# Graph attention layer followed by a top-two mixture-of-experts feed-forward network

A Trainium2 kernel in raw Bass, and a series of changes to it. Each change is traced through the code, then its result is given.

The kernel handles 8192 tokens as 16 groups of 512 in a software pipeline: in step `t` the engines work on groups `t` to `t - 4` for normalisation, attention scores, the second normalisation, routing and the scatter of rows to expert slots. The vector engine normalises and scores, the tensor engine transposes and multiplies into eight PSUM banks, and the scalar engine copies most results out and applies exponentials. A second phase loops over blocks of 512 expert rows, splits operands into high and low halves, reuses the same banks as `ps_h`, `ps_x`, `ps_y` and `ps_yt`, and scatters weighted rows back to DRAM. Semaphores that count finished work order the engines' reuse of buffers and banks.

## The inputs

The reference program's inputs, by name, type and shape:

~~~text
x: float32 [128, 64, 128]
adj: int32 [64, 64]
L0_gnn_W: float32 [128, 128]
L0_gnn_a: float32 [256, 1]
L0_ffn_Wg: float32 [8, 128]
L0_ffn_bg: float32 [8]
L0_ffn_W1: float32 [8, 512, 128]
L0_ffn_b1: float32 [8, 512]
L0_ffn_W2: float32 [8, 128, 512]
L0_ffn_b2: float32 [8, 128]
~~~

## The kernel

This version passes the check below. Parts that the changes do not touch are left out, as marked.

~~~python
import concourse.bass as bass
from concourse import mybir
from contextlib import ExitStack
F32 = mybir.dt.float32
F32R = mybir.dt.float32r
BF16 = mybir.dt.bfloat16
I32 = mybir.dt.int32
U32 = mybir.dt.uint32
ALU = mybir.AluOpType
ACT = mybir.ActivationFunctionType
AX = mybir.AxisListType.X
P = 128
NODES = 64
TOKENS = 128 * NODES
D = 128
H = 512
E = 8
SUB = 4
GROUP = SUB * P
GROUPS = TOKENS // GROUP
HC = H // P
WEIGHT, ID = D, D + 1
ROW = D + 2
CAP = TOKENS + GROUP
EPS = 1e-5
SLOPE = 0.2
BATCHES = [slice(0, 1), slice(1, 4), slice(4, 8), slice(8, 12), slice(12, GROUPS)]
BATCH = 4
FULL = TOKENS // GROUP
BUFS = 4
QUADS = 7
POOL_SUMS = 4
FILL_STEP, FILL_NORM, FILL_TABLE = 3, 8, 21
EARLY_SUMS = 6
STAGES = 5
MASKED = -1e30
META = 4
FIRST = 1
C_IDENT = 0
C_BEFORE = C_IDENT + P
C_EXPERT = C_BEFORE + P
C_BASE = C_EXPERT + 2 * SUB * E
C_TOKEN = C_BASE + SUB * E
C_PAD = C_TOKEN + 2 * SUB
C_FULL = C_PAD + SUB
C_END = C_FULL + FULL
def shape_constants(np):
    c = np.zeros((P, C_END), np.float32)
    c[:, C_IDENT:C_IDENT + P] = np.eye(P)
    c[:, C_BEFORE:C_BEFORE + P] = np.triu(np.ones((P, P)), 1)
    c[:, C_EXPERT:C_BASE] = np.tile(np.arange(E), 2 * SUB)
    c[:, C_BASE:C_TOKEN] = np.tile(np.arange(E) * CAP, SUB)
    for k in range(2):
        c[:, C_TOKEN + k * SUB:C_TOKEN + (k + 1) * SUB] = (np.arange(P)[:, None] * SUB + np.arange(SUB)[None, :]
                                                           + k * TOKENS - GROUP)
    c[:, C_PAD:C_FULL] = 2 * TOKENS + np.arange(P)[:, None] * SUB + np.arange(SUB)[None, :]
    c[:, C_FULL:C_END] = GROUP * (np.arange(FULL) + 1)
    return c
def gnn_moe_kernel(nc, x, adj, w, wt, a, wg_t, bg, w1_t, b1_t, w2_t, b2_t, consts, out):
    ctx = ExitStack()
    with ctx:
        def sb(name, shape, dt=F32):
            return ctx.enter_context(nc.sbuf_tensor(name, shape, dt))
        def sem(name):
            return ctx.enter_context(nc.semaphore(name))
        slots = nc.dram_tensor("expert_slots", [E * CAP, ROW], F32, kind="Internal").ap()
        moe_rows = nc.dram_tensor("moe_rows", [2 * TOKENS + GROUP, D], F32, kind="Internal").ap()
        moe_groups = moe_rows[0:2 * TOKENS, :].rearrange("(k g p s) d -> k g p (s d)", k=2, s=SUB, p=P)
        x_groups = x.rearrange("(g s p) d -> g p s d", s=SUB, p=P)
        out_groups = out.rearrange("(g s p) d -> g p s d", s=SUB, p=P)
        cst = sb("cst", [P, C_END])
        ident = cst[:, C_IDENT:C_IDENT + P]
        expert_no = cst[:, C_EXPERT:C_BASE].rearrange("p (k s e) -> p k s e", k=2, s=SUB)
        ident_b = sb("ident_b", [P, P], BF16)
        before_b = sb("before_b", [P, P], BF16)
        ones_b = sb("ones_b", [P, P], BF16)
        log_v = sb("log_v", [P, BATCH, SUB])
        root = sb("root", [P, BATCH, SUB])
        square = sb("square", [P, BATCH, SUB])
        act_scratch = sb("act_scratch", [P, 1])
        pool_scratch = sb("pool_scratch", [P, 1])
        w_sb = sb("w_sb", [P, D])
        wt_sb = sb("wt_sb", [P, D])
        a_sb = sb("a_sb", [P, 2])
        a_rep = sb("a_rep", [P, 2, P])
        w_a = sb("w_a", [P, 2, P])
        adj_i = sb("adj_i", [P, P], I32)
        mask_b = sb("mask_b", [P, SUB, P], BF16)
        wg_sb = sb("wg_sb", [P, E])
        bg_sb = sb("bg_sb", [P, E])
        b1_sb = sb("b1_sb", [P, E, HC])
        b2_sb = sb("b2_sb", [P, E])
        w1_raw = sb("w1_raw", [P, E, H])
# ... lines 94 to 99 left out
        x_all = sb("x_all", [P, GROUPS, SUB, D])
        bn1 = sb("bn1", [P, BATCH, SUB, 6])
        mv1 = sb("mv1", [P, GROUPS, SUB, 2])
        var1 = sb("var1", [P, GROUPS, SUB])
# ... lines 104 to 123 left out
        hrelu = sb("hrelu", [P, SUB, D])
        hexp = sb("hexp", [P, SUB, D])
        u = sb("u", [P, SUB, D])
        xr = sb("xr", [P, SUB, D])
        xn2 = [sb(f"xn2_{q}", [P, SUB, D]) for q in range(2)]
        rows = [sb(f"rows{q}", [P, 2, SUB, ROW]) for q in range(2)]
        xn2_t = sb("xn2_t", [P, GROUP])
        logit = sb("logit", [P, SUB, E])
        top = sb("top", [P, SUB, 8])
        top_i = sb("top_i", [P, SUB, 8], U32)
        gap = sb("gap", [P, SUB])
        gap_e = sb("gap_e", [P, SUB])
        gap_1 = sb("gap_1", [P, SUB])
        top_f = sb("top_f", [P, 2, SUB])
        above = sb("above", [P, SUB])
        chosen = sb("chosen", [P, 2, SUB, E])
        chosen_b = sb("chosen_b", [P, SUB, E], BF16)
        base = sb("base", [P, SUB, E])
        rank = sb("rank", [P, SUB, E])
        slot_p = sb("slot_p", [P, 2, SUB, E])
        slot_i = [sb(f"slot_i{q}", [P, 2 * SUB], I32) for q in range(2)]
        token_f = sb("token_f", [P, 2, SUB])
        count_f = sb("count_f", [P, GROUPS + 1, E])
        count_i = sb("count_i", [P, E], I32)
        blocks_f = sb("blocks_f", [P, E])
        blocks_i = sb("blocks_i", [P, E], I32)
        blocks_r = sb("blocks_r", [P, E])
        blocks_m = sb("blocks_m", [P, E])
        ones8 = sb("ones8", [P, E])
        until_f = sb("until_f", [P, E])
        until_i = sb("until_i", [P, E + 2], I32)
        late_f = sb("late_f", [P, GROUPS // 2 - 1])
        late_i = sb("late_i", [P, GROUPS // 2 - 1], I32)
        pairs_f = sb("pairs_f", [P, 1])
        short = sb("short", [P, FULL, 2, GROUPS // 2])
        due_f = sb("due_f", [P, FULL, 2])
        due_i = sb("due_i", [P, FULL, 2], I32)
        xs = sb("xs", [P, SUB, ROW])
        xh = sb("xh", [P, GROUP], F32R)
        xl = sb("xl", [P, GROUP], F32R)
        meta = sb("meta", [P, META, SUB, 2])
        hr = [v[:, :, :].rearrange("p s d -> p (s d)") for v in (z, score, prob, prob_t)]
        hh = sb("hh", [P, HC, GROUP], F32R)
        hl = sb("hl", [P, HC, GROUP], F32R)
        yb = sb("yb", [P, GROUP])
        ys = [hrelu, hexp, u, xr]
        ysi = [sb(f"ysi{b}", [P, SUB], I32) for b in range(BUFS)]
        def moe_in(k, g):
            free = E if k == 0 else E - 1
            home = ((w1_raw, w2_raw), (w1_hi, w1_lo, w2_hi))[k][g // free][:, g % free]
            return home.bitcast(F32) if len(home.shape) == 2 else home.bitcast(F32).rearrange("p c d -> p (c d)")
        bank = [ctx.enter_context(nc.psum_tensor(f"bank{n}", [P, 512], F32)) for n in range(8)]
        ps_t1, ps_z, ps_wh, ps_tp, ps_av, ps_t3, ps_route, ps_setup = bank
        ps_gate, ps_rank, ps_count = ps_route[:, 0:SUB * E], ps_setup[:, 0:SUB * E], ps_setup[:, 64:64 + E]
        ps_h = bank[0:4]
        ps_x, ps_y, ps_yt = bank[4:7]
        c_w = sem("c_w")
        c_wt = sem("c_wt")
        c_a = sem("c_a")
        c_adj0 = sem("c_adj0")
        c_adj1 = sem("c_adj1")
        c_cst = sem("c_cst")
        c_wg = sem("c_wg")
        c_bg = sem("c_bg")
        c_b1 = sem("c_b1")
        c_b2 = sem("c_b2")
        c_w1 = sem("c_w1")
        c_w2 = sem("c_w2")
        int_zeros = sem("int_zeros")
        row_zeros = sem("row_zeros")
        start_ok = sem("start_ok")
        a_rep_ok = sem("a_rep_ok")
        wa_ps = sem("wa_ps")
        wa_ok = sem("wa_ok")
        mask_ok = sem("mask_ok")
        pads_ok = sem("pads_ok")
        hi_ok = sem("hi_ok")
        lo_ok = sem("lo_ok")
        stats1_ok = sem("stats1_ok")
        stats2_ok = sem("stats2_ok")
        aggr1_ok = sem("aggr1_ok")
        aggr2_ok = sem("aggr2_ok")
        var1_ok = sem("var1_ok")
        var2_ok = sem("var2_ok")
        rstd1_ok = sem("rstd1_ok")
        log1_ok = sem("log1_ok")
        root1_ok = sem("root1_ok")
        square1_ok = sem("square1_ok")
        log2_ok = sem("log2_ok")
        root2_ok = sem("root2_ok")
        square2_ok = sem("square2_ok")
        rstd2_ok = sem("rstd2_ok")
        shift_ok = sem("shift_ok")
        xn1_ok = sem("xn1_ok")
        xn1_ps = sem("xn1_ps")
        xn1_t_ok = sem("xn1_t_ok")
        z_ps = sem("z_ps")
        wh_ps = sem("wh_ps")
        z_ok = sem("z_ok")
        wh_ok = sem("wh_ok")
        score_ok = sem("score_ok")
        max_ok = sem("max_ok")
        neg_ok = sem("neg_ok")
        exp_ok = sem("exp_ok")
        prob_ps = sem("prob_ps")
        prob_t_ok = sem("prob_t_ok")
        av_ps = sem("av_ps")
        inv_ok = sem("inv_ok")
        hrelu_ok = sem("hrelu_ok")
# ... lines 233 to 266 left out
        pool_sum_ok = sem("pool_sum_ok")
        table_ok = sem("table_ok")
        pads_out = sem("pads_out")
        pad0_out = sem("pad0_out")
# ... lines 271 to 291 left out
        scattered = [sem(f"scattered{b}") for b in range(BUFS)]
        def tiles(ap):
            return ap[:, :].rearrange("p (t j) -> p t j", t=SUB)
        def later(n):
            return not isinstance(n, int) or n > 0
        def by_steps(eng, step):
            def at(t):
                step(t, [t - n if 0 <= t - n < GROUPS else None for n in range(STAGES)], t % 2, t // 2)
            for t in range(E):
                at(t)
            with eng.Fori(E // 2, GROUPS // 2) as m:
                for q in range(2):
                    step(2 * m + q, [2 * m + (q - n) for n in range(STAGES)], q, m)
            for t in range(GROUPS, GROUPS + STAGES - 1):
                at(t)
        def block_bound(eng, e):
            return eng.value_load(until_i[0:1, e:e + 1], min_val=1, max_val=TOKENS * 2 // GROUP + E)
        def block_bounds(eng):
            eng.wait_ge(table_ok, 1)
            return [0] + [block_bound(eng, e) for e in range(E)]
        def pairs_and_rest(eng):
            eng.wait_ge(table_ok, 1)
            return [eng.value_load(until_i[0:1, E + n:E + n + 1], min_val=1, max_val=most) for n, most in ((0, E), (1, 2))]
        def all_sent(eng, pairs, rest):
            for b in range(2):
                eng.wait_ge(scattered[b], pairs * (16 * SUB) + 16 * SUB * QUADS)
            eng.wait_ge(scattered[2], rest * (16 * SUB) + 16 * SUB * QUADS)
            eng.wait_ge(scattered[3], 16 * SUB * (QUADS + 1))
        block = ctx.enter_context(nc.Block())
        @block.sync
        def _(sp):
# ... lines 323 to 342 left out
            def pass_on(m, q):
                g = 2 * m + q
                xn2_due, sent, passed = [v if isinstance(v, int) else nc.snap(v) for v in
                                         (SUB * g + SUB, 16 * 2 * SUB * m, 32 * g)]
                sp.wait_ge(xn2_ok, xn2_due)
                if later(m):
                    sp.wait_ge(rows_out[q], sent)
                if later(g):
                    sp.wait_ge(rowx_ok, passed)
                for k in range(2):
                    sp.dma_start(rows[q][:, k, :, 0:D], xn2[q][:, :, :]).then_inc(rowx_ok, 16)
# ... lines 354 to 358 left out
            sp.wait_ge(pads_ok, 1)
            sp.wait_ge(table_ok, 1)
            n = sp.value_load(count_i[0:1, 0:1], min_val=0, max_val=TOKENS)
            sp.dma_start(slots[bass.ds(n, GROUP), :].rearrange("(p s) r -> p s r", s=SUB), pad_rows[:, :, :]).then_inc(pad0_out, 16)
            def load_block(first_row, i):
                sp.wait_ge(xs_ps, i + FIRST)
                sp.wait_ge(meta_ok, i + FIRST)
                sp.dma_start(xs[:, :, :], slots[bass.ds(first_row, GROUP), :].rearrange("(p s) r -> p s r", s=SUB)
                             ).then_inc(xs_in, 16)
# ... lines 368 to 387 left out
            def read_plane(k, g):
                sp.dma_start(moe_in(k, g), moe_groups[k, g]).then_inc((moe_got, moe_got1)[k][g], 16)
# ... lines 390 to 409 left out
            def step(t, groups, q, m):
                gr = groups[4]
                if gr is not None:
                    pool.wait_ge(slot_ok, gr + 1)
                    pool.wait_ge(rowx_ok, 32 * (gr + 1))
                    pool.sem_inc(stood, 1)
                    for k in range(2):
                        for j in range(SUB):
                            nc.gpsimd.indirect_dma_start(
                                out=slots, out_offset=bass.IndirectOffsetOnAxis(
                                    ap=slot_i[q][:, k * SUB + j:k * SUB + j + 1], axis=0),
                                in_=rows[q][:, k, j, :], in_offset=None).then_inc(rows_out[q], 16)
            by_steps(pool, step)
            pairs, rest = pairs_and_rest(pool)
            def send_rows(i, b):
                pool.wait_ge(ys_ok, i + (FIRST + 2))
                pool.sem_inc(stood, 1)
                for t in range(SUB):
                    nc.gpsimd.indirect_dma_start(
                        out=moe_rows, out_offset=bass.IndirectOffsetOnAxis(ap=ysi[b][:, t:t + 1], axis=0),
                        in_=ys[b][:, t, :], in_offset=None).then_inc(scattered[b], 16)
            def land(b, sent):
                pool.wait_ge(scattered[b], sent * (16 * SUB))
                pool.sem_inc(landed, 1)
            def pool_sum(g):
                pool.wait_ge(moe_got[g], 16)
                x2 = x_all[:, g, :, :].rearrange("p s d -> p (s d)")
                nc.gpsimd.tensor_tensor(x2, x2, moe_in(0, g), ALU.add).then_inc(pool_sum_ok, 1)
# ... lines 438 to 457 left out
        def _(act):
# ... lines 459 to 461 left out
            def high_halves(e):
                act.wait_ge(c_w1, 16)
                act.wait_ge(c_w2, 16)
                nc.scalar.copy(w1_hi[:, bass.ds(e, 1), :].rearrange("p e h -> p (e h)"),
                               w1_raw[:, bass.ds(e, 1), :].rearrange("p e h -> p (e h)"))
                nc.scalar.copy(w2_hi[:, bass.ds(e, 1), :, :].rearrange("p e c d -> p (e c d)"),
                               w2_raw[:, bass.ds(e, 1), :, :].rearrange("p e c d -> p (e c d)")).then_inc(hi_ok, 1)
            act.wait_ge(wa_ps, 1)
            nc.scalar.copy(w_a[:, :, :], ps_setup[:, 0:2 * P].rearrange("p (k j) -> p k j", k=2)).then_inc(wa_ok, 1)
            def first_root(b):
                n = BATCHES[b].stop - BATCHES[b].start
                act.wait_ge(var1_ok, b + 1)
                if b > 0:
                    act.wait_ge(rstd1_ok, b)
                nc.scalar.activation(log_v[:, 0:n, :], var1[:, BATCHES[b], :], ACT.Ln).then_inc(log1_ok, 1)
                act.wait_ge(log1_ok, b + 1)
                nc.scalar.activation(root[:, 0:n, :], log_v[:, 0:n, :], ACT.Exp, scale=-0.5).then_inc(root1_ok, 1)
            def step(t, groups, q, m):
                g0, g1, gx, gl, _ = groups
                if isinstance(t, int) and t == 0:
                    first_root(0)
# ... lines 483 to 489 left out
                if g1 is not None:
                    act.wait_ge(prob_ps, g1 + 1)
                    if later(g1):
                        act.wait_ge(av_ps, g1)
                    nc.scalar.copy(prob_t[:, :, :], tiles(ps_tp)).then_inc(prob_t_ok, 1)
                if g0 is not None:
                    act.wait_ge(xn1_ps, g0 + 1)
                    if later(g0):
                        act.wait_ge(wh_ps, g0)
                    nc.scalar.copy(xn1_t[:, :], ps_t1[:, :]).then_inc(xn1_t_ok, 1)
                if gl is not None:
# ... lines 501 to 507 left out
                if g1 is not None:
# ... lines 509 to 513 left out
                    for j in range(SUB):
                        last = nc.scalar.activation(hrelu[:, j, :], tiles(ps_av)[:, j, :], ACT.Relu, scale=inv_sum[:, j:j + 1])
                    last.then_inc(hrelu_ok, 1)
                    for j in range(SUB):
                        last = nc.scalar.activation(hexp[:, j, :], tiles(ps_av)[:, j, :], ACT.Exp, scale=inv_sum[:, j:j + 1])
                    last.then_inc(hexp_ok, 1)
                if g0 is not None:
                    act.wait_ge(z_ps, g0 + 1)
                    if later(g0):
                        act.wait_ge(score_ok, g0)
                    nc.scalar.copy(z[:, :, :], tiles(ps_z)).then_inc(z_ok, 1)
                if gx is not None:
                    act.wait_ge(shift_ok, gx + 1)
# ... lines 527 to 531 left out
                if gx is not None:
                    act.wait_ge(xn2_ps, gx + 1)
                    if later(gx):
                        act.wait_ge(gate_ps, gx)
                    nc.scalar.copy(xn2_t[:, :], ps_t3[:, :]).then_inc(xn2_t_ok, 1)
                if g0 is not None:
                    act.wait_ge(wh_ps, g0 + 1)
                    nc.scalar.copy(wh[:, :, :], tiles(ps_wh)).then_inc(wh_ok, 1)
                if isinstance(t, int) and t + 1 < len(BATCHES):
                    first_root(t + 1)
                if not isinstance(t, int):
                    high_halves(2 * m + (q - E))
            by_steps(act, step)
            act.wait_ge(table_ok, 1)
            act.wait_ge(pads_ok, 1)
            act.wait_ge(c_b1, 16)
            act.wait_ge(c_b2, 16)
            def round_x(i):
                act.wait_ge(xs_ps, i + FIRST + 1)
                nc.scalar.copy(xh[:, :], ps_x[:, :]).then_inc(xh_ok, 1)
# ... lines 552 to 576 left out
        def _(dve):
# ... lines 578 to 582 left out
            dve.wait_ge(c_cst, 16)
            nc.vector.tensor_copy(ident_b[:, :], ident)
            nc.vector.tensor_copy(before_b[:, :], cst[:, C_BEFORE:C_BEFORE + P])
            nc.vector.tensor_copy(token_f[:, :, :], cst[:, C_TOKEN:C_PAD].rearrange("p (k s) -> p k s", k=2))
# ... lines 587 to 595 left out
            for t in range(SUB):
                last = nc.vector.tensor_scalar(mask_b[:, t, :], adj_i[:, :], 0, MASKED, ALU.is_le, ALU.mult)
            last.then_inc(mask_ok, 1)
            def first_stats(b):
                for g in range(BATCHES[b].start, BATCHES[b].stop):
                    dve.wait_ge(x_in[g % 2], 16 * (g // 2 + 1))
                    for j in range(SUB):
                        last = nc.vector.bn_stats(bn1[:, g - BATCHES[b].start, j, :], x_all[:, g, j, :])
                last.then_inc(stats1_ok, 1)
                dve.wait_ge(stats1_ok, b + 1)
                for g in range(BATCHES[b].start, BATCHES[b].stop):
                    for j in range(SUB):
                        last = nc.vector.bn_aggr(mv1[:, g, j, :], bn1[:, g - BATCHES[b].start, j, :])
                last.then_inc(aggr1_ok, 1)
                dve.wait_ge(aggr1_ok, b + 1)
                nc.vector.tensor_scalar(var1[:, BATCHES[b], :], mv1[:, BATCHES[b], :, 1], EPS, None, ALU.add).then_inc(var1_ok, 1)
            def first_rstd(b):
                n = BATCHES[b].stop - BATCHES[b].start
                dve.wait_ge(root1_ok, b + 1)
                nc.vector.tensor_tensor(square[:, 0:n, :], root[:, 0:n, :], root[:, 0:n, :], ALU.mult).then_inc(square1_ok, 1)
                dve.wait_ge(square1_ok, 2 * b + 1)
                nc.vector.scalar_tensor_tensor(square[:, 0:n, :], square[:, 0:n, :], -0.5, var1[:, BATCHES[b], :], ALU.mult, ALU.mult
                                               ).then_inc(square1_ok, 1)
                dve.wait_ge(square1_ok, 2 * b + 2)
                nc.vector.scalar_tensor_tensor(rstd1[:, BATCHES[b], :], square[:, 0:n, :], 1.5, root[:, 0:n, :], ALU.add, ALU.mult
                                               ).then_inc(rstd1_ok, 1)
            def step(t, groups, q, m):
                g0, g1, gx, gl, gr = groups
                if isinstance(t, int) and t == 0:
                    first_stats(0)
# ... lines 626 to 663 left out
                if g1 is not None:
                    dve.wait_ge(z_ok, g1 + 1)
                    nc.vector.scalar_tensor_tensor(score[:, :, :], z[:, :, :], SLOPE, z[:, :, :], ALU.mult, ALU.max
                                                   ).then_inc(score_ok, 1)
                if g1 is not None:
                    dve.wait_ge(score_ok, g1 + 1)
                    nc.vector.tensor_reduce(smax[:, :], score[:, :, :], AX, ALU.max).then_inc(max_ok, 1)
                for j in range(SUB):
# ... lines 672 to 689 left out
                if gx is not None:
                    dve.wait_ge(aggr2_ok, gx + 1)
                    nc.vector.tensor_scalar(var2[:, :], mv2[:, :, 1], EPS, None, ALU.add).then_inc(var2_ok, 1)
                if g0 is not None:
                    if isinstance(t, int) and t < len(BATCHES):
                        first_rstd(t)
                        dve.wait_ge(rstd1_ok, 1 + sum(g0 >= batch.start for batch in BATCHES[1:]))
                    if later(g0):
                        dve.wait_ge(xn1_ps, g0)
                    for j in range(SUB):
                        nc.vector.tensor_scalar(xn1[:, j, :], x_all[:, bass.ds(g0, 1), j, :].rearrange("p g d -> p (g d)"),
                                                mv1[:, bass.ds(g0, 1), j, 0], rstd1[:, bass.ds(g0, 1), j],
                                                ALU.subtract, ALU.mult
                                                ).then_inc(xn1_ok, 1)
# ... lines 704 to 767 left out
                if gl is not None:
# ... lines 769 to 772 left out
                    nc.vector.scalar_tensor_tensor(rows[1 - q][:, 1, :, ID].bitcast(I32), above[:, :], -float(TOKENS), token_f[:, 1, :],
                                                   ALU.mult, ALU.add).then_inc(rowid_ok, 1)
                if isinstance(t, int) and t + 1 < len(BATCHES):
                    first_stats(t + 1)
                if not isinstance(t, int):
                    low_halves(2 * m + (q - E))
            def low_halves(e):
                dve.wait_ge(hi_ok, e + 1)
                for lo, raw, hi in ((w1_lo[:, bass.ds(e, 1), :], w1_raw[:, bass.ds(e, 1), :], w1_hi[:, bass.ds(e, 1), :]),
                                    (w2_lo[:, bass.ds(e, 1), :, :], w2_raw[:, bass.ds(e, 1), :, :],
                                     w2_hi[:, bass.ds(e, 1), :, :])):
                    flat = "p e h -> p (e h)" if raw is not None and len(raw.shape) == 3 else "p e c d -> p (e c d)"
                    last = nc.vector.tensor_tensor(lo.rearrange(flat), raw.rearrange(flat), hi.rearrange(flat).bitcast(F32),
                                                   ALU.subtract)
                last.then_inc(lo_ok, 1)
# ... lines 788 to 817 left out
            nc.vector.tensor_scalar(due_i[:, :, :], due_f[:, :, :], 16.0 * 2 * SUB, 16.0 * 2 * SUB, ALU.mult, ALU.max
                                    ).then_inc(table_ok, 1)
            pairs, rest = pairs_and_rest(dve)
            def low_x(i):
                dve.wait_ge(xh_ok, i + 1)
                nc.vector.tensor_tensor(xl[:, :], ps_x[:, :], xh[:, :].bitcast(F32), ALU.subtract).then_inc(xl_ok, 1)
            def keep_meta(i):
                dve.wait_ge(xs_in, 16 * (i + 1))
                nc.vector.tensor_copy(meta[:, bass.ds(i & (META - 1), 1), :, :].rearrange("p n t k -> p (n t) k"),
                                      xs[:, :, WEIGHT:ROW]).then_inc(meta_ok, 1)
            def weigh(i, b, sent):
                kept = (i + META) & (META - 1)
                dve.wait_ge(meta_ok, i + FIRST + 1)
                dve.wait_ge(yt_ps, i + 2)
                if later(sent):
                    dve.wait_ge(scattered[b], sent * (16 * SUB))
                nc.vector.tensor_tensor(ys[b][:, :, :], tiles(ps_yt), meta[:, bass.ds(kept, 1), :, 0].rearrange("p n t -> p (n t)")
                                        [:, :, None].to_broadcast([P, SUB, D]), ALU.mult)
                nc.vector.tensor_copy(ysi[b][:, :], meta[:, bass.ds(kept, 1), :, 1].rearrange("p n t -> p (n t)").bitcast(I32)
                                      ).then_inc(ys_ok, 1)
# ... lines 838 to 847 left out
                    else:
                        dve.wait_ge(hh_odd_ok, HC // 2 * i + (c // 2 + 1))
                    nc.vector.tensor_tensor(hl[:, c, :], hr[c], hh[:, c, :].bitcast(F32), ALU.subtract
                                            ).then_inc(hl_ok, 1)
                low_x(i + 1)
            def turn(i, b, sent):
                halve_hidden(i + 1)
                weigh(i, b, sent)
            nc.vector.tensor_scalar(late_f[:, :], count_f[:, 2:GROUPS:2, E - 1], float(GROUP - 1), 1.0 / GROUP, ALU.add, ALU.mult
                                    ).then_inc(late_ok, 1)
            dve.wait_ge(late_ok, 1)
            nc.vector.tensor_scalar(late_i[:, :], late_f[:, :], 0.5 - 0.5 / GROUP, None, ALU.subtract).then_inc(late_ok, 1)
            dve.wait_ge(late_ok, 2)
            nc.vector.tensor_copy(late_f[:, :], late_i[:, :]).then_inc(late_ok, 1)
            dve.wait_ge(late_ok, 3)
            nc.vector.tensor_tensor(late_i[:, :], late_f[:, :], until_f[:, E - 2:E - 1].to_broadcast([P, GROUPS // 2 - 1]), ALU.add
                                    ).then_inc(late_ok, 1)
            keep_meta(0)
            low_x(0)
            halve_hidden(0)
            for b in range(BUFS):
                turn(b, b, 0)
            with dve.Fori(1, QUADS) as m:
                for b in range(BUFS):
                    turn(BUFS * m + b, b, m)
            with dve.Fori(0, pairs) as n:
                for b in range(2):
                    turn(2 * n + (BUFS * QUADS + b), b, n + QUADS)
            with dve.Fori(0, rest) as r:
                turn(2 * pairs + r + BUFS * QUADS, 2, r + QUADS)
            def low_sum(g):
                dve.wait_ge(moe_got[g], 16)
                x2 = x_all[:, g, :, :].rearrange("p s d -> p (s d)")
                nc.vector.tensor_tensor(x2, x2, moe_in(0, g), ALU.add).then_inc(sum_ok, 1)
            for g in range(EARLY_SUMS):
                low_sum(g)
            weigh(2 * pairs + rest + BUFS * QUADS, 3, QUADS)
            for g in range(EARLY_SUMS, GROUPS - POOL_SUMS):
                low_sum(g)
            for g in range(GROUPS):
                dve.wait_ge(moe_got1[g], 16)
                if g < GROUPS - POOL_SUMS:
                    dve.wait_ge(sum_ok, g + 1)
                else:
                    dve.wait_ge(pool_sum_ok, g - (GROUPS - POOL_SUMS) + 1)
                x2 = x_all[:, g, :, :].rearrange("p s d -> p (s d)")
                nc.vector.tensor_tensor(x2, x2, moe_in(1, g), ALU.add).then_inc(final_ok, 1)
        @block.tensor
        def _(pe):
            pe.wait_ge(c_cst, 16)
            pe.wait_ge(c_wt, 16)
            pe.wait_ge(a_rep_ok, 1)
            nc.tensor.matmul(ps_setup[:, 0:P], wt_sb[:, :], a_rep[:, 0, :], start=True, stop=True).then_inc(xs_ps, FIRST)
            nc.tensor.matmul(ps_setup[:, P:2 * P], wt_sb[:, :], a_rep[:, 1, :], start=True, stop=True).then_inc(wa_ps, 1)
            def fill(tile, n):
                for _ in range(n):
                    nc.tensor.matmul(tiles(tile), ident_b[:, :], mask_b[:, :, :], start=True, stop=True)
            def step(t, groups, q, m):
                g0, g1, gx, gl, _ = groups
                if g1 is not None:
                    if later(g1):
                        pe.wait_ge(prob_t_ok, g1)
                    fill(ps_tp, FILL_STEP)
                    for j in range(SUB):
                        pe.wait_ge(exp_ok, SUB * g1 + (j + 1))
                        last = nc.tensor.transpose(tiles(ps_tp)[:, j, :], prob[:, j, :], ident)
                    last.then_inc(prob_ps, 1)
                if g0 is not None:
                    if later(g0):
                        pe.wait_ge(xn1_t_ok, g0)
                    for j in range(SUB):
                        pe.wait_ge(xn1_ok, SUB * g0 + (j + 1))
                        last = nc.tensor.transpose(tiles(ps_t1)[:, j, :], xn1[:, j, :], ident)
                    last.then_inc(xn1_ps, 1)
                if g1 is not None:
                    pe.wait_ge(prob_t_ok, g1 + 1)
                    pe.wait_ge(wh_ok, g1 + 1)
                    if later(g1):
                        pe.wait_ge(hexp_ok, g1)
                    for j in range(SUB):
                        last = nc.tensor.matmul(tiles(ps_av)[:, j, :], prob_t[:, j, :], wh[:, j, :], start=True, stop=True)
                    last.then_inc(av_ps, 1)
                if gl is not None:
                    pe.wait_ge(chosenb_ok, gl + 1)
                    if later(gl):
                        pe.wait_ge(count_ok, gl)
                    nc.tensor.matmul(ps_rank, before_b[:, :], chosen_b[:, :, :], start=True, stop=False)
                    for j in range(SUB - 1):
                        nc.tensor.matmul(ps_rank[:, (j + 1) * E:SUB * E].rearrange("p (t e) -> p t e", e=E), ones_b[:, :],
                                         chosen_b[:, j:j + 1, :].to_broadcast([P, SUB - 1 - j, E]), start=False, stop=False)
                    for j in range(SUB):
                        last = nc.tensor.matmul(ps_count, ones_b[:, :], chosen_b[:, j, :], start=False, stop=j == SUB - 1)
                    last.then_inc(rank_ps, 1)
                if g0 is not None:
                    pe.wait_ge(xn1_t_ok, g0 + 1)
                    if later(g0):
                        pe.wait_ge(z_ok, g0)
                    else:
                        pe.wait_ge(wa_ok, 1)
                        pe.wait_ge(mask_ok, 1)
                    nc.tensor.matmul(ps_z[:, :], ident_b[:, :], mask_b[:, :, :], start=True, stop=False)
                    nc.tensor.matmul(ps_z[:, :], w_a[:, 1, :], xn1_t[:, :], start=False, stop=False)
                    for j in range(SUB):
                        last = nc.tensor.matmul(tiles(ps_z)[:, j, :], xn1_t[:, j * P:(j + 1) * P], w_a[:, 0, :],
                                                start=False, stop=j == SUB - 1)
                    last.then_inc(z_ps, 1)
                if gx is not None:
                    if later(gx):
                        pe.wait_ge(xn2_t_ok, gx)
                    fill(ps_t3, FILL_NORM)
                    for j in range(SUB):
                        pe.wait_ge(xn2_ok, SUB * gx + (j + 1))
                        last = nc.tensor.transpose(tiles(ps_t3)[:, j, :], xn2[q][:, j, :], ident)
                    last.then_inc(xn2_ps, 1)
                if g0 is not None:
                    if later(g0):
                        pe.wait_ge(wh_ok, g0)
                    else:
                        pe.wait_ge(c_w, 16)
                    for j in range(SUB):
                        last = nc.tensor.matmul(tiles(ps_wh)[:, j, :], xn1_t[:, j * P:(j + 1) * P], w_sb[:, :],
                                                start=True, stop=True)
                    last.then_inc(wh_ps, 1)
                if gx is not None:
                    pe.wait_ge(xn2_t_ok, gx + 1)
                    if later(gx):
                        pe.wait_ge(logit_ok, gx)
                    else:
                        pe.wait_ge(c_wg, 16)
                    for j in range(SUB):
                        last = nc.tensor.matmul(ps_gate[:, j * E:(j + 1) * E], xn2_t[:, j * P:(j + 1) * P], wg_sb[:, :],
                                                start=True, stop=True)
                    last.then_inc(gate_ps, 1)
            by_steps(pe, step)
            pe.wait_ge(table_ok, 1)
            pe.wait_ge(z_ok, GROUPS)
            fill(ps_z, FILL_TABLE)
            bounds = block_bounds(pe)
            def transpose_x(i):
                pe.wait_ge(xs_in, 16 * (i + 1))
                for t in range(SUB):
                    last = nc.tensor.transpose(ps_x[:, t * P:(t + 1) * P], xs[:, t, 0:D], ident)
                last.then_inc(xs_ps, 1)
            def transpose_y(i):
                pe.wait_ge(yb_ok, i + (FIRST + 1))
                pe.wait_ge(ys_ok, i + (1 + FIRST))
                for t in range(SUB):
                    last = nc.tensor.transpose(ps_yt[:, t * D:(t + 1) * D], yb[:, t * P:(t + 1) * P], ident)
                last.then_inc(yt_ps, 1)
            transpose_x(0)
            for e in range(E):
                pe.wait_ge(lo_ok, e + 1)
                with pe.Fori(bounds[e], bounds[e + 1]) as i:
                    pe.wait_ge(xh_ok, i + 1)
                    for c in range(HC):
                        chunk = slice(c * P, (c + 1) * P)
                        nc.tensor.matmul(ps_h[c][:, :], w1_hi[:, e, chunk], xh[:, :], start=True, stop=False)
                        nc.tensor.matmul(ps_h[c][:, :], w1_lo[:, e, chunk], xh[:, :], start=False, stop=False)
                        if c == 0:
                            pe.wait_ge(xl_ok, i + 1)
                        nc.tensor.matmul(ps_h[c][:, :], w1_hi[:, e, chunk], xl[:, :], start=False, stop=True
                                         ).then_inc(h_ps, 1)
                    transpose_x(i + 1)
                    transpose_y(i - 1)
                    for c in range(HC):
                        if c % 2 == 0:
                            pe.wait_ge(hh_even_ok, HC // 2 * i + (c // 2 + 1))
                        else:
                            pe.wait_ge(hh_odd_ok, HC // 2 * i + (c // 2 + 1))
                        nc.tensor.matmul(ps_y[:, :], w2_hi[:, e, c, :], hh[:, c, :], start=c == 0, stop=False)
                        nc.tensor.matmul(ps_y[:, :], w2_lo[:, e, c, :], hh[:, c, :], start=False, stop=False)
                        pe.wait_ge(hl_ok, HC * i + (c + 1))
                        last = nc.tensor.matmul(ps_y[:, :], w2_hi[:, e, c, :], hl[:, c, :], start=False, stop=c == HC - 1)
                    last.then_inc(y_ps, 1)
            transpose_y(bounds[E] - 1)
def kernel(x, adj, L0_gnn_W, L0_gnn_a, L0_ffn_Wg, L0_ffn_bg, L0_ffn_W1, L0_ffn_b1, L0_ffn_W2, L0_ffn_b2):
    import numpy as np
    import concourse.bacc as bacc
    from concourse.bass_utils import run_bass_kernel_spmd
    def laid(v):
        return np.ascontiguousarray(v)
    w1, w2 = np.asarray(L0_ffn_W1), np.asarray(L0_ffn_W2)
    arrays = {
        "x": laid(np.asarray(x).reshape(TOKENS, D)),
        "adj": laid(np.asarray(adj)),
        "w": laid(np.asarray(L0_gnn_W)),
        "wt": laid(np.asarray(L0_gnn_W).T),
        "a": laid(np.asarray(L0_gnn_a).reshape(2, D).T),
        "wg_t": laid(np.asarray(L0_ffn_Wg).T),
        "bg": laid(np.asarray(L0_ffn_bg)),
        "w1_t": laid(w1.transpose(2, 0, 1)),
# ... lines 1039 to 1044 left out
    aps = {n: nc.dram_tensor(n, v.shape, mybir.dt.from_np(v.dtype), kind="ExternalInput").ap() for n, v in arrays.items()}
    out = nc.dram_tensor("out", (TOKENS, D), F32, kind="ExternalOutput").ap()
# ... lines 1047 to 1050 left out
~~~

## The check

Each version is built for the chip and then run in the instruction-level simulator with its race detector on. The run must end, and the outputs must be finite and agree with the reference within bounds. A version can fail by a data race (a PSUM bank conflict among them), a semaphore race, a deadlock, NaN or inf, wrong values, a read of memory that it has not written, or a refusal by the build. The simulator fills memory that was never written with NaN and refuses most reads of bytes that still belong to an earlier tile.

## Change 1, to the kernel above

This one passes the check and is taken as given; a later change starts from it.

~~~diff
--- before.py
+++ after.py
@@ -907,7 +907,6 @@
                 if g1 is not None:
                     if later(g1):
                         pe.wait_ge(prob_t_ok, g1)
-                    fill(ps_tp, FILL_STEP)
                     for j in range(SUB):
                         pe.wait_ge(exp_ok, SUB * g1 + (j + 1))
                         last = nc.tensor.transpose(tiles(ps_tp)[:, j, :], prob[:, j, :], ident)
@@ -941,7 +940,7 @@
                 if g0 is not None:
                     pe.wait_ge(xn1_t_ok, g0 + 1)
                     if later(g0):
-                        pe.wait_ge(z_ok, g0)
+                        pe.wait_ge(score_ok, g0)
                     else:
                         pe.wait_ge(wa_ok, 1)
                         pe.wait_ge(mask_ok, 1)
@@ -954,7 +953,6 @@
                 if gx is not None:
                     if later(gx):
                         pe.wait_ge(xn2_t_ok, gx)
-                    fill(ps_t3, FILL_NORM)
                     for j in range(SUB):
                         pe.wait_ge(xn2_ok, SUB * gx + (j + 1))
                         last = nc.tensor.transpose(tiles(ps_t3)[:, j, :], xn2[q][:, j, :], ident)
@@ -979,9 +977,6 @@
                                                 start=True, stop=True)
                     last.then_inc(gate_ps, 1)
             by_steps(pe, step)
-            pe.wait_ge(table_ok, 1)
-            pe.wait_ge(z_ok, GROUPS)
-            fill(ps_z, FILL_TABLE)
             bounds = block_bounds(pe)
             def transpose_x(i):
                 pe.wait_ge(xs_in, 16 * (i + 1))
~~~

## Change 2, on top of change 1

This one passes the check and is taken as given; a later change starts from it.

~~~diff
--- before.py
+++ after.py
@@ -899,9 +899,6 @@
             pe.wait_ge(a_rep_ok, 1)
             nc.tensor.matmul(ps_setup[:, 0:P], wt_sb[:, :], a_rep[:, 0, :], start=True, stop=True).then_inc(xs_ps, FIRST)
             nc.tensor.matmul(ps_setup[:, P:2 * P], wt_sb[:, :], a_rep[:, 1, :], start=True, stop=True).then_inc(wa_ps, 1)
-            def fill(tile, n):
-                for _ in range(n):
-                    nc.tensor.matmul(tiles(tile), ident_b[:, :], mask_b[:, :, :], start=True, stop=True)
             def step(t, groups, q, m):
                 g0, g1, gx, gl, _ = groups
                 if g1 is not None:
@@ -940,7 +937,7 @@
                 if g0 is not None:
                     pe.wait_ge(xn1_t_ok, g0 + 1)
                     if later(g0):
-                        pe.wait_ge(score_ok, g0)
+                        pe.wait_ge(z_ok, g0)
                     else:
                         pe.wait_ge(wa_ok, 1)
                         pe.wait_ge(mask_ok, 1)
~~~

## Change 3, on top of change 2

~~~diff
--- before.py
+++ after.py
@@ -30,7 +30,7 @@
 BUFS = 4
 QUADS = 7
 POOL_SUMS = 4
-FILL_STEP, FILL_NORM, FILL_TABLE = 3, 8, 21
+FILL_STEP, FILL_NORM, FILL_TABLE = 4, 10, 28
 EARLY_SUMS = 6
 STAGES = 5
 MASKED = -1e30
@@ -175,6 +175,7 @@
         bank = [ctx.enter_context(nc.psum_tensor(f"bank{n}", [P, 512], F32)) for n in range(8)]
         ps_t1, ps_z, ps_wh, ps_tp, ps_av, ps_t3, ps_route, ps_setup = bank
         ps_gate, ps_rank, ps_count = ps_route[:, 0:SUB * E], ps_setup[:, 0:SUB * E], ps_setup[:, 64:64 + E]
+        ps_fill = ps_route[:, P:SUB * P]
         ps_h = bank[0:4]
         ps_x, ps_y, ps_yt = bank[4:7]
         c_w = sem("c_w")
@@ -899,9 +900,14 @@
             pe.wait_ge(a_rep_ok, 1)
             nc.tensor.matmul(ps_setup[:, 0:P], wt_sb[:, :], a_rep[:, 0, :], start=True, stop=True).then_inc(xs_ps, FIRST)
             nc.tensor.matmul(ps_setup[:, P:2 * P], wt_sb[:, :], a_rep[:, 1, :], start=True, stop=True).then_inc(wa_ps, 1)
+            def fill(n):
+                for _ in range(n):
+                    nc.tensor.matmul(ps_fill.rearrange("p (t j) -> p t j", j=P), ident_b[:, :], mask_b[:, 0:SUB - 1, :],
+                                     start=True, stop=True)
             def step(t, groups, q, m):
                 g0, g1, gx, gl, _ = groups
                 if g1 is not None:
+                    fill(FILL_STEP)
                     if later(g1):
                         pe.wait_ge(prob_t_ok, g1)
                     for j in range(SUB):
@@ -948,6 +954,7 @@
                                                 start=False, stop=j == SUB - 1)
                     last.then_inc(z_ps, 1)
                 if gx is not None:
+                    fill(FILL_NORM)
                     if later(gx):
                         pe.wait_ge(xn2_t_ok, gx)
                     for j in range(SUB):
@@ -974,6 +981,8 @@
                                                 start=True, stop=True)
                     last.then_inc(gate_ps, 1)
             by_steps(pe, step)
+            pe.wait_ge(table_ok, 1)
+            fill(FILL_TABLE)
             bounds = block_bounds(pe)
             def transpose_x(i):
                 pe.wait_ge(xs_in, 16 * (i + 1))
~~~

The change adds a `fill` that writes dummy matmuls into `ps_fill`, columns `P` to `SUB * P` of `ps_route`, and calls it in each step where `g1` or `gx` is a group and after `table_ok`. Two things are to be checked: whether `ident_b` and `mask_b` are complete before the first `fill`, and whether no `fill` matmul can run while another engine reads `ps_gate` in the same bank.

The first `fill` runs in step 1, where `g1` is 0. In step 0, `g0` is 0, so the tensor engine took the `else` branch with `pe.wait_ge(mask_ok, 1)`. `mask_ok` is raised by the last of four `mask_b` writes, and the `ident_b` copy stands ahead of those on the vector engine's strict FIFO queue. Both operands are complete.

`ps_fill` and `ps_gate` are columns 128–511 and 0–31 of `ps_route`, one bank. In step 2, `gx` is 0 and the last gate matmul raises `gate_ps` to 1, which releases the read of `ps_gate` that `logit_ok` reports. Step 3 opens with `fill(FILL_STEP)`, above `pe.wait_ge(prob_t_ok, g1)`: four matmuls follow the gate matmuls with no wait between. The guard for that read, `pe.wait_ge(logit_ok, gx)` with `gx = 1`, stands near the end of step 3.

Nothing orders the read against these writes. The Trainium skill's PSUM page counts this as a collision even on disjoint columns. `fill(FILL_NORM)` in step 3 is issued later, below `pe.wait_ge(chosenb_ok, gl + 1)`; steps 1 and 2 fill before any gate result exists.

Verdict: it fails with a data race.

Result: the version failed with a data race.

~~~text
PsumBankConflict: PSUM bank conflict (core 0): DVE READ(bank6) and the earlier PE WRITE(bank6) both use PSUM bank 6, partitions 0-31, and nothing orders them: the earlier instruction is PE instruction #90 and engine DVE is only synchronized with PE instructions through #86. Two engines may not access one 2048-byte PSUM bank within the same 32-partition quadrant at the same time, reads included and whether or not their bytes overlap (here partitions 0-127 on PE and 0-127 on DVE): the bank is one single-ported RAM per partition and the hardware does not arbitrate. On trn2 the NEFF runs to completion and NRT reports TRAINIUM_NC_ERROR_TYPE_PSUM_COLLISION (NRT_EXEC_COMPLETED_WITH_ERR, code 1004), a colliding read can return corrupted data and a colliding Activation or DVE write is mostly dropped; measured for every pairing of a PE write, an Activation read or write and a DVE read or write in one block, clean across quadrants and across banks. Order the two with a semaphore wait, or put them on different banks. (neuron-cc's scheduler fences such pairs, in a pass concourse does not run; Tile serializes the accesses to each PSUM bank.)
[cut]
~~~

## Change 4, to the kernel above

~~~diff
--- before.py
+++ after.py
@@ -30,7 +30,7 @@
 BUFS = 4
 QUADS = 7
 POOL_SUMS = 4
-FILL_STEP, FILL_NORM, FILL_TABLE = 3, 8, 21
+FILL_STEP, FILL_NORM, FILL_TABLE = 4, 10, 28
 EARLY_SUMS = 6
 STAGES = 5
 MASKED = -1e30
~~~

The change raises the number of dummy matmuls that `fill` issues, from 3, 8 and 21 to 4, 10 and 28. Two things are to be checked: whether every added matmul into `ps_tp`, `ps_t3` and `ps_z` follows the last read of that bank's earlier contents, and whether the later transposes and `ps_h` matmuls replace all that `fill` wrote before anything reads it.

`fill(ps_tp, FILL_STEP)` stands below `pe.wait_ge(prob_t_ok, g1)`, and the scalar engine's copy out of `ps_tp` raises `prob_t_ok` once per group, so all earlier groups are read. `fill(ps_t3, FILL_NORM)` stands below `pe.wait_ge(xn2_t_ok, gx)`, raised by the copy out of `ps_t3`. For group 0 neither bank has earlier contents. `fill(ps_z, FILL_TABLE)` follows `pe.wait_ge(z_ok, GROUPS)`, so all 16 copies out of `ps_z` are done. Each wait precedes the whole Python loop in `fill`, so it covers 4, 10 or 28 matmuls as it covers one.

Every `fill` matmul has `start=True`, so repeats overwrite and never accumulate. Four transposes of 128 columns then rewrite all 512 columns of `ps_tp` or `ps_t3`, and `prob_ps` or `xn2_ps` is raised only on the last. `ps_z` is `ps_h[1]`, whose first matmul has `start=True` and writes 512 columns from `xh`. The Trainium skill's TensorE page says matmuls complete in program order, so these replace the filler before `prob_ps`, `xn2_ps` or `h_ps` releases a reader.

Verdict: it passes the check.

Result: the version passed the check.

## Change 5, on top of change 4

~~~diff
--- before.py
+++ after.py
@@ -24,18 +24,20 @@
 CAP = TOKENS + GROUP
 EPS = 1e-5
 SLOPE = 0.2
-BATCHES = [slice(0, 1), slice(1, 4), slice(4, 8), slice(8, 12), slice(12, GROUPS)]
-BATCH = 4
+AHEAD = 4
+BATCHES = [slice(0, 1), slice(1, AHEAD)]
+BATCH = AHEAD - 1
 FULL = TOKENS // GROUP
 BUFS = 4
 QUADS = 7
 POOL_SUMS = 4
-FILL_STEP, FILL_NORM, FILL_TABLE = 4, 10, 28
+FILL_STEP, FILL_NORM, FILL_TABLE = 3, 8, 45
 EARLY_SUMS = 6
 STAGES = 5
 MASKED = -1e30
 META = 4
 FIRST = 1
+HIGH, LOW = 9, 10
 C_IDENT = 0
 C_BEFORE = C_IDENT + P
 C_EXPERT = C_BEFORE + P
~~~

The change shortens `BATCHES` to two slices ending at `AHEAD`, sets `BATCH` to 3, alters the `FILL_*` counts and defines `HIGH` and `LOW`. Two things are to be checked: whether `bn1`, `log_v`, `root` and `square` at depth `BATCH` hold the largest slice, and whether `mv1` and `rstd1` are written for every group before `xn1` is computed from them.

The two slices cover one group and three groups. `bn1`, `log_v`, `root` and `square` are allocated with `BATCH = 3`, and the code indexes them with `g - BATCHES[b].start`, at most 2, or with `0:n`, where `n` is at most 3. The largest slice fits.

`first_stats(b)` writes `mv1[:, g, j, :]` through `bn_aggr` for `g` in `BATCHES[b]`. It is called with 0 at the start of step 0 and with `t + 1` while `t + 1 < len(BATCHES)`, which now means 1 only. The slices therefore reach groups 0 to 3, while `GROUPS` is 16. The `xn1` line runs for every `g0`. In steps 0 to 3 its statistics exist, and `first_rstd` has run for both slices by step 1. In step 4, `t < len(BATCHES)` is false, so neither `first_rstd` nor the `rstd1_ok` wait is issued, and the vector engine goes on to `mv1[:, bass.ds(g0, 1), j, 0]` with `g0 = 4`.

That column was never written. `rstd1` for group 4 is missing too, through `first_rstd`, but the same instruction names it after `mv1`. The normalisation of group 4 reads unwritten memory.

Verdict: it reads memory that it has not written, or goes out of bounds.

Result: the version read memory that it had not written, or went out of bounds.

~~~text
RuntimeError: Attempt to read data for sbuf tensor mv1 (id: 35) accessed memory that's uninitialized
~~~
